# Re-planned PSUM banks and engine schedules for the layer-0 FFN, with the last K/V steps' weight splits moved earlier

A Trainium2 kernel in raw Bass, reviewed for correctness before it was run.

## The reference

~~~python
import numpy as np
import jax
import jax.numpy as jnp
def _softmax(x, axis=-1):
    return jax.nn.softmax(x, axis=axis)
def _gelu(x):
    return jax.nn.gelu(x, approximate=True)
def _silu(x):
    return jax.nn.silu(x)
def _sigmoid(x):
    return jax.nn.sigmoid(x)
def _layernorm(x, axis=-1, eps=1e-05):
    m = jnp.mean(x, axis=axis, keepdims=True)
    v = jnp.var(x, axis=axis, keepdims=True)
    return (x - m) / jnp.sqrt(v + eps)
def _scatter_add(tgt, idx, src, axis=0):
    return tgt.at[idx].add(src)
def _segment_sum(src, seg, n):
    return jax.ops.segment_sum(src, seg, n)
kernel_name = 'mk_xattn_ffn_d2_seqx_r4_9ff374'
def setup_inputs(seed: int=0):
    np.random.seed(seed)
    _w = jnp.asarray
    def _rec_inputs():
        import jax
        import jax.numpy as jnp
        _rk = jax.random.key(seed)
        x = -0.000125 + 0.9999 * jax.random.normal(jax.random.fold_in(_rk, 1), (2, 512, 1024), jnp.float32)
        _lenS = 512 - jax.random.randint(jax.random.fold_in(_rk, 7), (2,), 0, max(1, 512 // 4) + 1, jnp.int32)
        _lenS2 = 1024 - jax.random.randint(jax.random.fold_in(_rk, 8), (2,), 0, max(1, 1024 // 4) + 1, jnp.int32)
        _ctx_4096P = jax.random.normal(jax.random.fold_in(_rk, 11), (2, 16, 1024), jnp.float32)
        _ctx_4096c = jax.random.dirichlet(jax.random.fold_in(_rk, 511), 0.3 * jnp.ones((16,), jnp.float32), (2, 1024))
        _ctx_4096t = jnp.einsum('bsk,bkd->bsd', _ctx_4096c, _ctx_4096P)
        _ctx_4096t = _ctx_4096t * jax.lax.rsqrt(jnp.mean(jnp.square(_ctx_4096t)) + 1e-12) * 0.953939
        ctx_4096 = -5.72187e-05 + 0.999849 * (_ctx_4096t + 0.3 * jax.random.normal(jax.random.fold_in(_rk, 611), (2, 1024, 1024), jnp.float32))
        _validS = jnp.arange(512)[None, :] < _lenS[:, None]
        _validS2 = jnp.arange(1024)[None, :] < _lenS2[:, None]
        _causal = jnp.tril(jnp.ones((512, 512), dtype=bool))
        mask_BxSxS2_ff0 = jnp.where(jnp.ones((2, 512, 1024), dtype=bool), 0.0, -1000000000.0).astype(jnp.float32)
        return (x, ctx_4096, mask_BxSxS2_ff0)
    x, ctx_4096, mask_BxSxS2_ff0 = _rec_inputs()
    def _L0_xattn_setup():
        import jax, jax.numpy as jnp
        import numpy as np
        QMIN = 0.0
        QMAX = 255.0
        def fake_quant(x, scale, zp):
            s = scale.reshape(())
            z = zp.reshape(())
            q = jnp.clip(jnp.round(x / s + z), QMIN, QMAX)
            return (q - z) * s
        key = jax.random.key(seed)
        k1, k2 = jax.random.split(key)
        B, M, K, N = (4, 512, 1024, 1024)
        x1 = jax.random.normal(k1, (B, M, K), dtype=jnp.float32)
        x2 = jax.random.normal(k2, (B, K, N), dtype=jnp.float32)
        x1_scale = jnp.full((1,), 8.0 / 255.0, dtype=jnp.float32)
        x1_zp = jnp.full((1,), 128.0, dtype=jnp.float32)
        x2_scale = jnp.full((1,), 8.0 / 255.0, dtype=jnp.float32)
        x2_zp = jnp.full((1,), 128.0, dtype=jnp.float32)
        return {'x1': x1, 'x2': x2, 'x1_scale': x1_scale, 'x1_zp': x1_zp, 'x2_scale': x2_scale, 'x2_zp': x2_zp}
    _L0_xattn_all = _L0_xattn_setup()
    _L0_xattn_in = {k: v for k, v in _L0_xattn_all.items() if k in ('x1_scale', 'x1_zp', 'x2_scale', 'x2_zp')}
    del _L0_xattn_all
    def _L0_ffn_setup():
        import jax, jax.numpy as jnp
        import numpy as np
        IMAGE_START_POS = 34
        Q_START = IMAGE_START_POS + 144 + 1
        Q_END = -1
        LORA_ALPHA = 32
        LORA_RANK = 16
        SCALING = LORA_ALPHA / LORA_RANK
        key = jax.random.key(seed)
        ks = jax.random.split(key, 7)
        B_, S, D, O, E, R = (4, 512, 1024, 1024, 8, LORA_RANK)
        s = 0.02
        return {'x': jax.random.normal(ks[0], (B_, S, D), jnp.float32), 'W': jax.random.normal(ks[1], (O, D), jnp.float32) * s, 'b': jax.random.normal(ks[2], (O,), jnp.float32) * s, 'A': jax.random.normal(ks[3], (E, R, D), jnp.float32) * s, 'B': jax.random.normal(ks[4], (E, O, R), jnp.float32) * s, 'router_W': jax.random.normal(ks[5], (E, D), jnp.float32) * s, 'router_b': jax.random.normal(ks[6], (E,), jnp.float32) * s}
    _L0_ffn_all = _L0_ffn_setup()
    _L0_ffn_in = {k: v for k, v in _L0_ffn_all.items() if k in ('W', 'b', 'A', 'B', 'router_W', 'router_b')}
    del _L0_ffn_all
    def _L1_xattn_setup():
        import jax, jax.numpy as jnp
        import numpy as np
        BS, SEQ, D_MODEL = (4, 256, 1024)
        N_Q_HEADS, N_KV_HEADS, D_K, D_V = (32, 8, 128, 128)
        ROPE_BASE = 10000.0
        def _rotate_half(x):
            x1, x2 = jnp.split(x, 2, axis=-1)
            return jnp.concatenate([-x2, x1], axis=-1)
        def _apply_rope(x, pos0):
            d = x.shape[-1]
            seq = x.shape[2]
            inv_freq = 1.0 / ROPE_BASE ** (jnp.arange(0, d, 2, dtype=jnp.float32) / d)
            pos = (pos0 + jnp.arange(seq)).astype(jnp.float32)
            ang = pos[:, None] * inv_freq[None, :]
            cos = jnp.concatenate([jnp.cos(ang), jnp.cos(ang)], axis=-1)
            sin = jnp.concatenate([jnp.sin(ang), jnp.sin(ang)], axis=-1)
            return x * cos[None, None] + _rotate_half(x) * sin[None, None]
        key = jax.random.key(seed)
        ks = jax.random.split(key, 8)
        w_scale = 0.02
        return {'query': jax.random.normal(ks[0], (BS, SEQ, D_MODEL), dtype=jnp.float32), 'key': jax.random.normal(ks[1], (BS, SEQ, D_MODEL), dtype=jnp.float32), 'value': jax.random.normal(ks[2], (BS, SEQ, D_MODEL), dtype=jnp.float32), 'mask': jnp.zeros((BS, SEQ, SEQ), dtype=jnp.float32), 'wq': jax.random.normal(ks[3], (D_MODEL, N_Q_HEADS * D_K), dtype=jnp.float32) * w_scale, 'wk': jax.random.normal(ks[4], (D_MODEL, N_KV_HEADS * D_K), dtype=jnp.float32) * w_scale, 'wv': jax.random.normal(ks[5], (D_MODEL, N_KV_HEADS * D_V), dtype=jnp.float32) * w_scale, 'wo': jax.random.normal(ks[6], (N_Q_HEADS * D_V, D_MODEL), dtype=jnp.float32) * w_scale, 'curr_seq_pos': 0}
    _L1_xattn_all = _L1_xattn_setup()
    _L1_xattn_in = {k: v for k, v in _L1_xattn_all.items() if k in ('wq', 'wk', 'wv', 'wo')}
    del _L1_xattn_all
    def _L1_ffn_setup():
        import jax, jax.numpy as jnp
        import numpy as np
        NUM_EXPERTS = 4
        HIDDEN = 1024
        RANK = 8
        ALPHA = 8.0
        SCALE = ALPHA / RANK
        key = jax.random.key(seed)
        ks = jax.random.split(key, 6)
        B, T, H, E, R = (4, 1024, HIDDEN, NUM_EXPERTS, RANK)
        x = jax.random.normal(ks[0], (B, T, H), dtype=jnp.float32)
        W_up = jax.random.normal(ks[1], (H, H), dtype=jnp.float32) / np.sqrt(H)
        gate_w = jax.random.normal(ks[2], (E, H), dtype=jnp.float32) / np.sqrt(H)
        expert_bias = jnp.zeros((E,), dtype=jnp.float32)
        lora_A = jax.random.normal(ks[3], (E, R, H), dtype=jnp.float32) / np.sqrt(H)
        lora_B = jax.random.normal(ks[4], (E, H, R), dtype=jnp.float32) * 0.01
        return {'x': x, 'W_up': W_up, 'gate_w': gate_w, 'expert_bias': expert_bias, 'lora_A': lora_A, 'lora_B': lora_B}
    _L1_ffn_all = _L1_ffn_setup()
    _L1_ffn_in = {k: v for k, v in _L1_ffn_all.items() if k in ('W_up', 'gate_w', 'expert_bias', 'lora_A', 'lora_B')}
    del _L1_ffn_all
    return {'x': x, 'ctx_4096': ctx_4096, 'mask_BxSxS2_ff0': mask_BxSxS2_ff0, 'L0_xattn_x1_scale': _L0_xattn_in['x1_scale'], 'L0_xattn_x1_zp': _L0_xattn_in['x1_zp'], 'L0_xattn_x2_scale': _L0_xattn_in['x2_scale'], 'L0_xattn_x2_zp': _L0_xattn_in['x2_zp'], 'L0_ffn_W': _L0_ffn_in['W'], 'L0_ffn_b': _L0_ffn_in['b'], 'L0_ffn_A': _L0_ffn_in['A'], 'L0_ffn_B': _L0_ffn_in['B'], 'L0_ffn_router_W': _L0_ffn_in['router_W'], 'L0_ffn_router_b': _L0_ffn_in['router_b'], 'L1_xattn_wq': _L1_xattn_in['wq'], 'L1_xattn_wk': _L1_xattn_in['wk'], 'L1_xattn_wv': _L1_xattn_in['wv'], 'L1_xattn_wo': _L1_xattn_in['wo'], 'L1_ffn_W_up': _L1_ffn_in['W_up'], 'L1_ffn_gate_w': _L1_ffn_in['gate_w'], 'L1_ffn_expert_bias': _L1_ffn_in['expert_bias'], 'L1_ffn_lora_A': _L1_ffn_in['lora_A'], 'L1_ffn_lora_B': _L1_ffn_in['lora_B']}
def reference(x, ctx_4096, mask_BxSxS2_ff0, L0_xattn_x1_scale, L0_xattn_x1_zp, L0_xattn_x2_scale, L0_xattn_x2_zp, L0_ffn_W, L0_ffn_b, L0_ffn_A, L0_ffn_B, L0_ffn_router_W, L0_ffn_router_b, L1_xattn_wq, L1_xattn_wk, L1_xattn_wv, L1_xattn_wo, L1_ffn_W_up, L1_ffn_gate_w, L1_ffn_expert_bias, L1_ffn_lora_A, L1_ffn_lora_B):
    import jax
    import jax.numpy as jnp
    def _L0_xattn_ref(x1, x2, x1_scale, x1_zp, x2_scale, x2_zp):
        import jax, jax.numpy as jnp
        import numpy as np
        QMIN = 0.0
        QMAX = 255.0
        def fake_quant(x, scale, zp):
            s = scale.reshape(())
            z = zp.reshape(())
            q = jnp.clip(jnp.round(x / s + z), QMIN, QMAX)
            return (q - z) * s
        q1 = fake_quant(x1, x1_scale, x1_zp)
        q2 = fake_quant(x2, x2_scale, x2_zp)
        return jnp.matmul(q1, q2)
    def _L0_ffn_ref(x, W, b, A, B, router_W, router_b):
        import jax, jax.numpy as jnp
        import numpy as np
        IMAGE_START_POS = 34
        Q_START = IMAGE_START_POS + 144 + 1
        Q_END = -1
        LORA_ALPHA = 32
        LORA_RANK = 16
        SCALING = LORA_ALPHA / LORA_RANK
        x_q = x[:, Q_START:Q_END, :]
        q = x_q.mean(axis=1)
        logits = q @ router_W.T + router_b
        routing = jax.nn.softmax(logits, axis=-1)
        base = x @ W.T + b
        t = jnp.einsum('bsd,erd->bser', x, A)
        lora = jnp.einsum('bser,eor,be->bso', t, B, routing) * SCALING
        return base + lora
    def _L1_xattn_ref(query, key, value, mask, wq, wk, wv, wo, curr_seq_pos):
        import jax, jax.numpy as jnp
        import numpy as np
        BS, SEQ, D_MODEL = (4, 256, 1024)
        N_Q_HEADS, N_KV_HEADS, D_K, D_V = (32, 8, 128, 128)
        ROPE_BASE = 10000.0
        def _rotate_half(x):
            x1, x2 = jnp.split(x, 2, axis=-1)
            return jnp.concatenate([-x2, x1], axis=-1)
        def _apply_rope(x, pos0):
            d = x.shape[-1]
            seq = x.shape[2]
            inv_freq = 1.0 / ROPE_BASE ** (jnp.arange(0, d, 2, dtype=jnp.float32) / d)
            pos = (pos0 + jnp.arange(seq)).astype(jnp.float32)
            ang = pos[:, None] * inv_freq[None, :]
            cos = jnp.concatenate([jnp.cos(ang), jnp.cos(ang)], axis=-1)
            sin = jnp.concatenate([jnp.sin(ang), jnp.sin(ang)], axis=-1)
            return x * cos[None, None] + _rotate_half(x) * sin[None, None]
        bs, sq, _ = query.shape
        n_groups = N_Q_HEADS // N_KV_HEADS
        q = (query @ wq).reshape(bs, sq, N_Q_HEADS, D_K).transpose((0, 2, 1, 3))
        sk = key.shape[1]
        k = (key @ wk).reshape(bs, sk, N_KV_HEADS, 1, D_K)
        k = jnp.repeat(k, n_groups, axis=3).reshape(bs, sk, N_Q_HEADS, D_K).transpose((0, 2, 1, 3))
        v = (value @ wv).reshape(bs, sk, N_KV_HEADS, 1, D_V)
        v = jnp.repeat(v, n_groups, axis=3).reshape(bs, sk, N_Q_HEADS, D_V).transpose((0, 2, 1, 3))
        scale = jnp.sqrt(jnp.float32(D_K))
        q = _apply_rope(q, curr_seq_pos)
        k = _apply_rope(k, curr_seq_pos)
        raw = jnp.einsum('bhqd,bhkd->bhqk', q, k) / scale
        masked = raw + mask[:bs, None, curr_seq_pos:curr_seq_pos + sq, :sk]
        attn = jax.nn.softmax(masked, axis=-1)
        out = jnp.einsum('bhqk,bhkd->bhqd', attn, v)
        out = out.transpose((0, 2, 1, 3)).reshape(bs, sq, N_Q_HEADS * D_V)
        return out @ wo
    def _L1_ffn_ref(x, W_up, gate_w, expert_bias, lora_A, lora_B):
        import jax, jax.numpy as jnp
        import numpy as np
        NUM_EXPERTS = 4
        HIDDEN = 1024
        RANK = 8
        ALPHA = 8.0
        SCALE = ALPHA / RANK
        B, T, H = x.shape
        E = gate_w.shape[0]
        x_flat = x.reshape(-1, H)
        logits = x_flat @ gate_w.T + expert_bias
        top1 = jnp.argmax(logits, axis=-1)
        one_hot = jax.nn.one_hot(top1, E, dtype=x_flat.dtype)
        base_out = jnp.einsum('bth,oh->bto', x, W_up)
        z = jnp.einsum('nh,erh->ner', x_flat, lora_A)
        d = jnp.einsum('ner,ehr->neh', z, lora_B) * SCALE
        delta = jnp.einsum('neh,ne->nh', d, one_hot)
        return base_out + delta.reshape(B, T, H)
    x = x + _L0_xattn_ref(_layernorm(x, axis=-1), ctx_4096, L0_xattn_x1_scale, L0_xattn_x1_zp, L0_xattn_x2_scale, L0_xattn_x2_zp)
    x = x + _L0_ffn_ref(_layernorm(x, axis=-1), L0_ffn_W, L0_ffn_b, L0_ffn_A, L0_ffn_B, L0_ffn_router_W, L0_ffn_router_b)
    x = x + _L1_xattn_ref(_layernorm(x, axis=-1), ctx_4096, ctx_4096, mask_BxSxS2_ff0, L1_xattn_wq, L1_xattn_wk, L1_xattn_wv, L1_xattn_wo, 0)
    x = x + _L1_ffn_ref(_layernorm(x, axis=-1), L1_ffn_W_up, L1_ffn_gate_w, L1_ffn_expert_bias, L1_ffn_lora_A, L1_ffn_lora_B)
    return x
_drawn_inputs = setup_inputs
def setup_inputs(seed=0):
    import zlib
    import numpy as np
    out = dict(_drawn_inputs(seed))
    spreads = {'L1_ffn_expert_bias': (0.0, 2.0)}
    factors = {'L0_ffn_b': 24.141,
     'L0_ffn_A': 8.0,
     'L0_ffn_B': 8.0,
     'L0_ffn_router_W': 8.0,
     'L0_ffn_router_b': 8.0,
     'L1_xattn_wq': 8.0,
     'L1_xattn_wk': 8.0,
     'L1_xattn_wv': 3.705,
     'L1_xattn_wo': 3.743,
     'L1_ffn_gate_w': 8.0,
     'L1_ffn_lora_A': 8.0,
     'L1_ffn_lora_B': 8.0}
    for name, (base, spread) in spreads.items():
        noise = np.random.default_rng([zlib.crc32(name.encode()), seed]).standard_normal(out[name].shape)
        drawn = base * np.exp(spread * noise) if base else spread * noise
        out[name] = jnp.asarray(drawn.astype(out[name].dtype))
    for name, factor in factors.items():
        out[name] = (out[name] * factor).astype(out[name].dtype)
    return out
~~~

## The kernel before

This version passed the check below.

Parts that the change does not touch are left out, as marked.

~~~python
from contextlib import ExitStack
import concourse.bass as bass
from concourse import mybir
F32 = mybir.dt.float32
F32R = mybir.dt.float32r
BF16 = mybir.dt.bfloat16
F16 = mybir.dt.float16
I32 = mybir.dt.int32
ALU = mybir.AluOpType
ACT = mybir.ActivationFunctionType
AX = mybir.AxisListType.X
MAGIC = 12582912.0
EPS = 1e-5
LOWEST = -3.4028234663852886e38
class Signal:
    def __init__(self, nc, ctx, name, order, step=1):
        self.sem = ctx.enter_context(nc.semaphore(name))
        self.step = step
        self.value = {key: (n + 1) * step for n, key in enumerate(order)}
        self.last = len(order) * step
    def __getitem__(self, key):
        return self.value[key]
# ... lines 23 to 33 left out
RAW = (
    "w0:0 c0:1 c1:2 w1:0 c2:1 c3:2 c4:0 c5:1 c6:2 c7:0 w2:1 x0:2 w3:0 w4:1 x1:2 w5:0 x2:2 w6:1 x3:2 w7:0 x4:2 w8:1 "
    "x5:2 w9:0 x6:2 w10:1 x7:2 w11:0 w12:1 x8:2 w13:0 w14:1 x9:2 w15:0 w16:1 c8:2 w17:0 c9:1 c10:2 c11:1 c12:2 c13:0 "
    "c14:1 c15:2 w18:0 w19:1 x10:2 w20:0 w21:1 x11:2 w22:0 x12:2 w23:1 x13:2 w24:0 x14:2 w25:1 x15:2 w26:0 w27:1 "
    "w28:0 w29:1 w30:0 c16:2 w31:1 w32:0 c18:2 c17:1 c19:0 w33:1 c20:2 c21:0 c22:1 c23:2"
)
RAW_SLOT = {key: int(slot) for key, slot in (one.split(":") for one in RAW.split())}
RAW_ORDER = list(RAW_SLOT)
RAW_BEFORE = {}
for _slot in range(3):
    _in = [key for key in RAW_ORDER if RAW_SLOT[key] == _slot]
    RAW_BEFORE.update(zip(_in[1:], _in))
SPLIT_ORDER = (
    ["w0", "c0", "c1", "w1", "c2", "c3", "c4", "c5", "c6", "c7"] + [f"w{n}" for n in range(2, 17)]
    + ["c8", "c9", "c10", "w17", "c11", "c12", "c13", "c14", "c15"] + [f"w{n}" for n in range(18, 32)]
    + ["c16", "w32", "c17", "c18", "c19", "w33", "c20", "c21", "c22", "c23"]
)
LO_ON_POOL = [f"w{n}" for n in range(4, 32, 2) if n != 18]
LO_ON_DVE = [key for key in SPLIT_ORDER if key not in LO_ON_POOL]
KS = [s for s in range(64) if s // 2 % 2 == 1]
VS = [s for s in range(64) if s // 2 % 2 == 0]
KV_BANKS = [0, 1, 2, 3, 6]
LNS = (
    [("x", i) for i in range(8)] + [("f", i) for i in range(6)] + [("h", 0), ("h", 1), ("h", 2), ("f", 6), ("h", 3),
    ("f", 7), ("h", 4), ("h", 5), ("h", 6), ("h", 7)] + [("y", i) for i in range(8)]
)
LN_AT = {key: n for n, key in enumerate(LNS)}
TEMP = {("x", i): (0, 1, 2, 0)[i % 4] for i in range(8)}
TEMP.update({("f", i): (0, 1, 2, 0, 2, 0, 1, 0)[i] for i in range(8)})
TEMP.update({("h", i): (1, 3, 2, 3, 1, 3, 0, 2)[i] for i in range(8)})
TEMP.update({("r", 0): 1, ("r", 1): 2})
L0_TEMP = [1, 2, 1, 2, 1, 2, 1, 2]
L0_BANKS = [7, 4, 5]
FFN_BANKS = [[0, 1], [2, 6]] + [[3, 0], [1, 2]] * 3
W_ORDER = [("q", n) for n in range(8)]
for _p in range(1, 65):
    if _p < 61:
        W_ORDER += [("q", 2 * _p + 6), ("o", _p + 1, 0), ("o", _p + 1, 1), ("q", 2 * _p + 7)]
    else:
        W_ORDER += [("o", _p + 1, 0), ("o", _p + 1, 1)]
W_AT = {key: n for n, key in enumerate(W_ORDER)}
W_SLOT = [n % 4 if n < 250 else 2 + n % 2 for n in range(len(W_ORDER))]
W_BEFORE = {n: max([m for m in range(n) if W_SLOT[m] == W_SLOT[n]], default=None) for n in range(len(W_ORDER))}
UP_AT = {(62, 2): 0, (62, 3): 1, (63, 0): 2, (63, 1): 3, (63, 2): 4, (63, 3): 5, (64, 0): 6, (64, 1): 7}
UP_LOAD_AT = {(62, 0): 0, (62, 1): 1, (62, 2): 2, (62, 3): 3, (63, 0): 4, (63, 1): 5, (63, 2): 6, (63, 3): 7}
def build_in(nc, ctx, A, out):
    def alloc(stack, name, shape, dt=F32):
        return stack.enter_context(nc.sbuf_tensor(name, shape, dt))
    def signal(name, order, step=1):
        return Signal(nc, ctx, name, list(order), step)
    ps = ctx.enter_context(nc.psum_tensor("ps", [128, 8, 512], F32))
    k_d = nc.dram_tensor("k_scratch", [16, 128, 2, 1024], F32, kind="Internal").ap()
    v_d = nc.dram_tensor("v_scratch", [16, 128, 2, 1024], F16, kind="Internal").ap()
    h_d = nc.dram_tensor("h_scratch", [2, 128, 8, 2, 512], F32, kind="Internal").ap()
    x2_d = nc.dram_tensor("x2_scratch", [8, 128, 1024], F32, kind="Internal").ap()
    x3_d = nc.dram_tensor("x3_scratch", [8, 128, 1024], F32, kind="Internal").ap()
    def bank(b):
        return ps[:, b, :]
    def pair(b):
        return fl(ps[:, b:b + 2, :])
    identf = alloc(ctx, "identf", [128, 128])
    sm = alloc(ctx, "sm", [128, 4, 20])
# ... lines 96 to 234 left out
    def steps():
        for s in range(64):
            if s % 32 == 0:
                yield [0 + s, 1 + s, 2 + s, 3 + s]
            elif s % 32 > 3:
                yield [s]
    def group_order(group):
# ... lines 242 to 250 left out
    X_NORM_AT = {0: 0, 8: 1, 12: 2, 16: 3, 25: 4, 36: 5, 40: 6, 44: 7}
    X_QUANTISE_AT = {6: 0, 10: 1, 14: 2, 18: 3, 26: 4, 38: 5, 42: 6, 46: 7}
    A_TURN_AT = {9: 0, 14: 1, 18: 2, 22: 3, 29: 4, 41: 5, 45: 6, 50: 7}
    C_LOAD_AT = {4: 1, 6: 2, 8: 3, 10: 4, 12: 5, 14: 6, 16: 7, 20: 8, 24: 9, 38: 11, 40: 12, 42: 13, 44: 14, 46: 15}
    C_QUANTISE_AT = {0: 0, 5: 1, 7: 2, 9: 3, 11: 4, 13: 5, 15: 6, 17: 7, 25: 8, 27: 9, 37: 10, 39: 11, 41: 12, 43: 13,
                     45: 14, 47: 15}
    L0_AT = {24: 0, 53: 1}
    FFN_NORM_AT = {49: 0, 55: 1, 57: 2, 59: 3}
    FFN_TURN_AT = {56: 0, 59: 1}
    BIAS_AT = {56: 0, 57: 1, 60: 2, 61: 3}
# ... lines 261 to 298 left out
    v_l0 = signal("v_l0", [(b, n, j) for b in range(2) for n in range(8) for j in range(2)])
    v_h2 = signal("v_h2", range(8))
    v_rt = signal("v_rt", [(b, j) for b in range(2) for j in range(8)])
    v_ts = signal("v_ts", range(2))
    v_tl = signal("v_tl", range(2))
    v_x2 = signal("v_x2", [(i, nh) for i in range(8) for nh in range(2)])
    v_qr = signal("v_qr", heads)
    v_max = signal("v_max", range(256))
# ... lines 307 to 367 left out
    def lo_done(e, key):
        if key[0] == "x":
            e.wait_ge(v_bq.sem, v_bq[key])
        elif key in LO_ON_DVE:
            e.wait_ge(v_lo.sem, v_lo[key])
        else:
# ... lines 374 to 377 left out
    def sync_program(e):
# ... lines 379 to 407 left out
        for group in steps():
# ... lines 409 to 433 left out
            if s == 60:
                load_raw("w32")
                load_raw("c18")
            if s == 62:
                load_raw("c17")
            if s == 55:
                e.wait_ge(v_l0.sem, v_l0[1, 7, 1])
# ... lines 441 to 448 left out
            if s == 63:
                load_raw("c19")
            if s - 1 in KS:
                store(s - 1)
# ... lines 453 to 457 left out
        for c in range(21, 24):
            load_raw(f"c{c}")
        def store_x2(i):
            e.wait_ge(v_x2.sem, v_x2[i, 1])
            e.dma_start(x2_d[i], x_tile(i)).then_inc(d_x[i].sem, 16)
        def store_h(tile):
# ... lines 464 to 484 left out
                if G > 0:
                    e.wait_ge(t_av.sem, t_av[4 * (G - 1) + 3])
                e.dma_start_transpose(vsb[:, :, :], v_d[G].rearrange("p a b -> p (a b)")).then_inc(d_v.sem, 16)
        def turn_p(n):
            H, i = n // 4, n % 4
            e.wait_ge(v_pl.sem, v_pl[n])
            if H > 1:
                e.wait_ge(t_av.sem, t_av[H - 2])
            e.dma_start_transpose(pT[:, H % 2, :, i * 128:i * 128 + 128], pp[:, n % 3, :]).then_inc(d_pt[i].sem, 16)
        def load_mask(b, i):
            e.dma_start(mask[:, i, :], A["mask"][b * 4 + i]).then_inc(d_m[i].sem, 16)
        def load_x3(i):
            e.wait_ge(d_xs[i % 4].sem, d_xs[i % 4][i // 4])
            if i >= 3:
                e.wait_ge(v_y.sem, v_y[i - 3, 1])
            e.dma_start(x3[:, i % 3, :], x3_d[i]).then_inc(d_x3[i % 3].sem, 16)
        def load_up(k):
            if k > 2:
                e.wait_ge(p_up.sem, p_up[k - 3])
            elif k == 0:
                e.wait_ge(p_wlo.sem, p_wlo[W_AT["o", 62, 1]])
            elif k == 1:
                e.wait_ge(p_qlo.sem, p_qlo.last)
            else:
                e.wait_ge(v_qr.sem, v_qr.last)
            e.dma_start(raw3(k), A["up"][k]).then_inc(d_r3[k % 3].sem, 16)
        store_x2(0)
        store_x2(1)
        store_h(0)
        store_x2(2)
        store_h(1)
        store_h(2)
        store_x2(3)
        store_h(3)
        store_x2(4)
        for i in range(4):
            e.wait_ge(d_x[i].sem, d_x[i]["store"])
        e.wait_ge(v_h.sem, v_h["h", 3])
        load_h(0, 0)
        e.wait_ge(t_kv.sem, t_kv[63])
        weights_split(e)
        load_w(("q", 0))
        store_h(4)
        store_x2(5)
        load_h(0, 1)
        load_w(("q", 1))
        store_h(5)
        store_x2(6)
        load_w(("q", 2))
        e.wait_ge(v_h.sem, v_h["h", 5])
        for i in (4, 5):
            e.wait_ge(d_x[i].sem, d_x[i]["store"])
        load_h(0, 2)
        for n in range(3, 6):
            load_w(("q", n))
        store_h(6)
        store_x2(7)
        e.wait_ge(v_h.sem, v_h["h", 7])
        e.wait_ge(p_xb.sem, p_xb[7])
        for i in (6, 7):
            e.wait_ge(d_x[i].sem, d_x[i]["store"])
# ... lines 546 to 618 left out
    def tensor_program(e):
# ... lines 620 to 652 left out
        def l0_product(b):
# ... lines 654 to 663 left out
            for n in range(8):
                i, nh = n // 2, n % 2
                if n in (1, 2):
                    e.wait_ge(v_ctab.sem, v_ctab[b, n - 1])
                elif n:
                    e.wait_ge(v_l0.sem, v_l0[b, n - 3, 0])
                for k in range(8):
                    m = e.matmul(bank(L0_BANKS[n % 3]), a1T[:, k, i * 128:i * 128 + 128], bq[:, k, nh * 512:nh * 512 + 512],
                                 start=k == 0, stop=k == 7)
                m.then_inc(t_l0.sem, 1)
        def turn_tile(key, bk):
            e.wait_ge(v_h.sem, v_h[key])
            for j in range(8):
                m = e.transpose(ps[:, bk + j // 4, j % 4 * 128:j % 4 * 128 + 128], temp(key)[:, j * 128:j * 128 + 128],
                                identf[:, :])
            m.then_inc(t_htr.sem, 1)
        def ffn_turn(tile):
            if 0 < tile < 4 or tile > 4:
                e.wait_ge(v_h2.sem, v_h2[tile - 1])
            elif tile == 0:
                e.wait_ge(d_const["identf"].sem, 16)
                e.wait_ge(v_l0.sem, v_l0[1, 7, 0])
            else:
                e.wait_ge(v_x2.sem, v_x2[1, 1])
                e.wait_ge(v_ts.sem, v_ts[0])
            turn_tile(("f", tile), 4 if tile < 4 else 6)
        def h_turn(tile):
            if tile:
                e.wait_ge(v_klo.sem, v_klo[tile - 1, 1])
            else:
                e.wait_ge(v_h2.sem, v_h2[3])
            turn_tile(("h", tile), 4)
        def router_end(b):
            e.wait_ge(v_rt.sem, v_rt[b, 2])
            if b == 0:
                e.wait_ge(d_const["rw"].sem, 16)
                e.wait_ge(d_const["rb"].sem, 16)
                e.wait_ge(a_a1T.sem, a_a1T[7])
            else:
                e.wait_ge(v_h2.sem, v_h2[7])
            for k in range(8):
                m = e.matmul(ps[:, 7 - b, 0:8], temp(("r", b))[:, k * 128:k * 128 + 128], small[:, 64 + k * 8:72 + k * 8],
                             start=k == 0, stop=k == 7)
            m.then_inc(t_rt.sem, 1)
        for group in steps():
            s = group[0]
            if s in L0_AT:
                l0_product(L0_AT[s])
            kv_products(group)
            if s in A_TURN_AT:
                a_turn(A_TURN_AT[s])
            if s in FFN_TURN_AT:
                ffn_turn(FFN_TURN_AT[s])
        def lora_t(b):
            if b == 0:
                e.wait_ge(a_hi.sem, a_hi["w32"])
                e.wait_ge(v_lo.sem, v_lo["w32"])
                e.wait_ge(v_l0.sem, v_l0[1, 6, 0])
                e.wait_ge(v_rt.sem, v_rt[0, 3])
            e.wait_ge(v_h2.sem, v_h2[4 * b + 3])
            for k in range(8):
                m = mm3(e, bank(7), wh[:, 0, k * 128:k * 128 + 128], wl[:, 0, k * 128:k * 128 + 128], h2h[:, k, :],
                        h2l[:, k, :], k == 0, k == 7)
            m.then_inc(t_lt.sem, 1)
        def ffn_main(tile, k, nh, bk):
            i = tile % 4
            m = mm3(e, bank(bk), h2h[:, k, i * 128:i * 128 + 128], h2l[:, k, i * 128:i * 128 + 128],
                    slot(16 + k, 0)[:, nh * 512:nh * 512 + 512], slot(16 + k, 1)[:, nh * 512:nh * 512 + 512], k == 0, False)
            if k == 7:
                m.then_inc(t_fm.sem, 1)
        def ffn_half(tile, nh):
            if (tile, nh) == (2, 0):
                e.wait_ge(v_kr.sem, v_kr[63])
            elif tile < 4:
                e.wait_ge(v_x2.sem, v_x2[{(2, 1): (0, 0), (3, 0): (0, 1), (3, 1): (1, 0)}[tile, nh]])
            else:
                e.wait_ge(v_x2.sem, v_x2[tile - 2, nh])
            e.wait_ge(v_h2.sem, v_h2[tile])
            for k in range(8):
                ffn_main(tile, k, nh, FFN_BANKS[tile][nh])
        def ffn_end(tile):
            b, i = tile // 4, tile % 4
            if i == 0:
                e.wait_ge(v_tl.sem, v_tl[b])
            if tile == 0:
                e.wait_ge(a_hi.sem, a_hi["w33"])
                e.wait_ge(v_lo.sem, v_lo["w33"])
            for nh in range(2):
                mm3(e, bank(FFN_BANKS[tile][nh]), ts_sb[:, 0, i * 128:i * 128 + 128], ts_sb[:, 1, i * 128:i * 128 + 128],
                    wh[:, 1, nh * 512:nh * 512 + 512], wl[:, 1, nh * 512:nh * 512 + 512], False, True
                    ).then_inc(t_fl.sem, 1)
        e.wait_ge(v_h2.sem, v_h2[1])
        e.wait_ge(v_klo.sem, v_klo[61])
        for k in range(9):
            if k < 8:
                e.wait_ge(a_hi.sem, a_hi[f"c{16 + k}"])
                lo_done(e, f"c{16 + k}")
            if k == 1:
                e.wait_ge(v_kr.sem, v_kr[62])
            if k in (2, 5):
                ffn_turn(2 + k // 5)
            if k == 8:
                router_end(0)
            for i in range(2):
                for nh in range(2):
                    if 0 <= k - i < 8:
                        ffn_main(i, k - i, nh, FFN_BANKS[i][nh])
        lora_t(0)
        ffn_half(2, 0)
        ffn_end(0)
        ffn_end(1)
        ffn_half(2, 1)
        ffn_turn(4)
        h_turn(0)
        ffn_end(2)
        ffn_half(3, 0)
        h_turn(1)
        ffn_turn(5)
        ffn_half(3, 1)
        h_turn(2)
        ffn_turn(6)
        ffn_end(3)
        ffn_half(4, 0)
        ffn_half(4, 1)
        h_turn(3)
        ffn_turn(7)
        ffn_half(5, 0)
        lora_t(1)
        router_end(1)
        ffn_half(5, 1)
        ffn_end(4)
        ffn_end(5)
        ffn_half(6, 0)
        h_turn(4)
        ffn_half(6, 1)
        ffn_end(6)
        h_turn(5)
        ffn_half(7, 0)
        ffn_half(7, 1)
        h_turn(6)
        ffn_end(7)
        def q_part(H, w, bk=5):
            if w % 2 == 0:
                n = W_AT["q", 2 * H + w // 2]
                e.wait_ge(p_wlo.sem, p_wlo[n])
            if H % 32 == 0 or H == 1 or (H == 33 and w == 0):
                e.wait_ge(d_h[w].sem, d_h[w][H // 32])
            if w == 0 and H > 2:
                e.wait_ge(v_qr.sem, v_qr[H - 1])
            elif w == 0 and H == 2:
                e.wait_ge(v_klo.sem, v_klo[7, 1])
            for k in (2 * w, 2 * w + 1):
                sl = (2 * H + k // 4) % 3
                c = k % 4 * 128
                m = mm3(e, bank(bk), wqh[:, sl, c:c + 128], wql[:, sl, c:c + 128], hT(k, 0), hT(k, 1), k == 0, k == 7)
            m.then_inc(t_q.sem, 1)
        def scores(n):
            H, i = n // 4, n % 4
            G, o = H // 4, H % 2
            if i == 0:
                e.wait_ge(p_qlo.sem, p_qlo[H])
                if H % 4 == 0:
                    e.wait_ge(d_k[G % 2].sem, d_k[G % 2][G])
            if n < 2:
                e.wait_ge(v_x2.sem, v_x2[7, n])
            else:
                e.wait_ge(v_max.sem, v_max[n - 2])
            for nh in range(2):
                m = mm3(e, bank(n % 2 * 2 + nh), qsb[:, o, 0, i * 128:i * 128 + 128], qsb[:, o, 1, i * 128:i * 128 + 128],
                        ksb[:, G % 2, 0, nh * 512:nh * 512 + 512], ksb[:, G % 2, 1, nh * 512:nh * 512 + 512], True, True)
            m.then_inc(t_s.sem, 1)
        def values(H):
            for i in range(4):
                e.wait_ge(d_pt[i].sem, d_pt[i][H])
            if H % 4 == 0:
                e.wait_ge(d_v.sem, d_v[H // 4])
            if H == 0:
                e.wait_ge(v_klo.sem, v_klo[7, 0])
            else:
                e.wait_ge(v_olo.sem, v_olo[H - 1])
            for k in range(8):
                m = mm3(e, bank(4), vsb[:, k, :], vsb[:, 8 + k, :],
                        pT[:, H % 2, k, :], pT[:, H % 2, 8 + k, :], k == 0, k == 7)
            m.then_inc(t_av.sem, 1)
        def wo_part(q, i):
            if not has_wo(q):
                return
            j, nh = (q - 2) // 2, q % 2
            if i == 0:
                e.wait_ge(p_wlo.sem, p_wlo[W_AT["o", q, 1]])
                e.wait_ge(v_olo.sem, v_olo[2 * j + 1])
            if q == 2 and i < 2:
                e.wait_ge(v_qr.sem, v_qr[1 - i])
            elif i < 2:
                e.wait_ge(v_xa.sem, v_xa[q - 1, i + 2])
            else:
# ... lines 860 to 892 left out
        def main3(i, k, nh, bk):
# ... lines 894 to 898 left out
            if k == 0:
                if i > 1:
                    e.wait_ge(v_y.sem, v_y[i - 2, nh])
                elif i == 0:
                    e.wait_ge(v_max.sem, v_max.last)
                elif nh == 0:
                    e.wait_ge(v_olo.sem, v_olo.last)
                else:
# ... lines 907 to 909 left out
        for w in (0, 1):
            if w == 0:
                e.wait_ge(v_h2.sem, v_h2[7])
            q_part(0, w, 7)
        e.wait_ge(v_rt.sem, v_rt[1, 3])
        for w in (0, 1):
            q_part(1, w, 6)
        h_turn(7)
        q_part(0, 2, 7)
        q_part(1, 2, 6)
# ... lines 920 to 971 left out
    def vector_program(e):
# ... lines 973 to 1006 left out
        R = small[:, 0:8]
        def kv_end(s):
            o = s % 2
            e.wait_ge(t_kv.sem, t_kv[s])
# ... lines 1011 to 1078 left out
        def ffn_norm(tile):
            before = {3: ("f", 0), 4: ("f", 2), 5: ("f", 3), 6: ("h", 0), 7: ("h", 2)}.get(tile)
            if before:
                if before == ("f", 2):
                    e.wait_ge(t_htr.sem, t_htr["f", 2])
                elif before == ("h", 2):
                    e.wait_ge(t_htr.sem, t_htr["f", 5])
                else:
# ... lines 1087 to 1090 left out
        def ffn_lo(tile):
            bk, i = 4 if tile < 4 else 6, tile % 4
            e.wait_ge(a_h2.sem, a_h2[tile])
            tt(h2l[:, :, i * 128:i * 128 + 128], pair(bk).rearrange("p (k t) -> p k t", k=8),
               f32(h2h[:, :, i * 128:i * 128 + 128]), ALU.subtract).then_inc(v_h2.sem, 1)
        def router(b):
            e.wait_ge(v_h2.sem, v_h2[4 * b + 3])
            e.tensor_reduce(small[:, 8:16], f32(h2h[:, :, 179:511]), AX, ALU.add)
            e.tensor_reduce(small[:, 16:24], f32(h2l[:, :, 179:511]), AX, ALU.add).then_inc(v_rt.sem, 1)
# ... lines 1100 to 1106 left out
            e.tensor_copy(temp(("r", b)).rearrange("p (k m) -> p k m", k=8),
                          small[:, 8:16].unsqueeze(2).broadcast_to([128, 8, 128])).then_inc(v_rt.sem, 1)
        def router_end(b):
            e.wait_ge(t_rt.sem, t_rt[b])
            e.scalar_tensor_tensor(out=small[:, 16:24], in0=ps[:, 7 - b, 0:8], scalar=1.0 / 332.0, in1=small[:, 40:48],
# ... lines 1112 to 1122 left out
        def lora_scale(b):
# ... lines 1124 to 1129 left out
            tt(ts_sb[:, 1, :], u_sb[:, 0, :], f32(ts_sb[:, 0, :]), ALU.subtract).then_inc(v_tl.sem, 1)
        def ffn_end(tile):
            x = x_tile(tile)
            for nh in range(2):
                xs = x[:, nh * 512:nh * 512 + 512]
                e.wait_ge(t_fl.sem, t_fl[tile, nh])
                if nh == 0:
                    e.wait_ge(p_xb.sem, p_xb[tile])
                tt(xs, bank(FFN_BANKS[tile][nh]), xs, ALU.add).then_inc(v_x2.sem, 1)
            before = {0: ("r", 0), 2: ("f", 4), 3: ("h", 1), 4: ("f", 6), 5: ("h", 3), 6: ("f", 7), 7: ("r", 1)}.get(tile)
            if before == ("r", 0):
                e.wait_ge(t_rt.sem, t_rt[0])
            elif before == ("r", 1):
                e.wait_ge(t_rt.sem, t_rt[1])
            elif before:
                e.wait_ge(t_htr.sem, t_htr[before])
            if tile == 6:
                e.wait_ge(t_htr.sem, t_htr["f", 7])
            e.wait_ge(v_x2.sem, v_x2[tile, 1])
            layernorm(("h", tile), x, temp(("h", tile))).then_inc(v_h.sem, 1)
        def h_lo(tile):
# ... lines 1151 to 1162 left out
        e.tensor_scalar(scal[:, 9:10], scal[:, 6:7], scal[:, 7:8], 1024.0, ALU.mult, ALU.mult).then_inc(v_scal.sem, 1)
        e.wait_ge(v_scal.sem, v_scal[1])
        for group in steps():
            s = group[0]
            for r in halves_done(s):
                v_end(r)
            if s in L0_AT:
                l0_end(L0_AT[s])
            if s == 32:
                for c in range(12, 16):
                    split_lo(f"c{c}")
            if len(group) > 1:
                split_lo("w2" if s == 0 else "w18")
                kv_end(s)
                kv_end(s + 1)
                kv_end(s + 2)
                v_end(s)
                v_end(s + 1)
                split_lo("w3" if s == 0 else "w19")
                kv_end(s + 3)
            elif s == 30:
                kv_end(s)
                split_lo("c9")
                split_lo("c10")
            elif s == 31:
                split_lo("w17")
                kv_end(s)
                split_lo("c11")
            elif s == 63:
                split_lo("c17")
                split_lo("c18")
                kv_end(s)
            else:
                kv_end(s)
                if s % 4 == 3 or s == 61:
                    split_lo(f"w{s // 2 + 2}")
                if s == 29:
                    split_lo("c8")
                if s == 59:
                    split_lo("c16")
            if s in X_NORM_AT:
                x_norm(X_NORM_AT[s])
            if s in C_QUANTISE_AT:
                c_quantise(C_QUANTISE_AT[s])
            if s in X_QUANTISE_AT:
                x_quantise(X_QUANTISE_AT[s])
            if s - 1 in FFN_TURN_AT:
                ffn_lo(FFN_TURN_AT[s - 1])
            if s in FFN_NORM_AT:
                ffn_norm(FFN_NORM_AT[s])
        for key in ("c19", "w33", "c20"):
            split_lo(key)
        ffn_lo(2)
        split_lo("c21")
        split_lo("c22")
        ffn_lo(3)
        split_lo("c23")
        router(0)
        ffn_norm(4)
        router_end(0)
        ffn_norm(5)
        lora_scale(0)
        ffn_end(0)
        ffn_end(1)
        ffn_lo(4)
        h_lo(0)
        ffn_end(2)
        ffn_norm(6)
        h_lo(1)
        ffn_lo(5)
        h_lo(2)
        ffn_lo(6)
        ffn_end(3)
        ffn_norm(7)
        h_lo(3)
        ffn_lo(7)
        router(1)
        router_end(1)
        lora_scale(1)
        ffn_end(4)
        h_lo(4)
        ffn_end(5)
        h_lo(5)
        ffn_end(6)
        h_lo(6)
        ffn_end(7)
        h_lo(7)
        def q_end(H, bk=5):
            e.wait_ge(t_q.sem, t_q[H, 3])
            if H == 0:
                e.wait_ge(d_const["cosq"].sem, 16)
                e.wait_ge(d_const["sinq"].sem, 16)
                e.wait_ge(t_fl.sem, t_fl.last)
            else:
                e.wait_ge(p_qlo.sem, p_qlo[H - 1])
            rope(bank(bk), cosq[:, :], sinq[:, :], ua[:, :], ta[:, :]).then_inc(v_qr.sem, 1)
        def scores_max(n):
            H, i = n // 4, n % 4
            c = st[:, H % 4, :]
            e.wait_ge(t_s.sem, t_s[n])
            if H % 32 == 0:
# ... lines 1264 to 1383 left out
    def scalar_program(e):
        def split_hi(key):
            n, r = int(key[1:]), RAW_SLOT[key]
            e.wait_ge(d_raw[r].sem, d_raw[r][key])
# ... lines 1388 to 1391 left out
            e.copy(split_dst(key, 0), raw[:, r, :]).then_inc(a_hi.sem, 1)
        def kv_end(s):
            o = s % 2
            if s in KS:
# ... lines 1396 to 1398 left out
                e.copy(khl[:, o, 0, :], u_sb[:, o, :]).then_inc(a_khi.sem, 1)
            elif o == 1:
                e.wait_ge(v_sc.sem, v_sc[s // 4, 6])
                for r in (s - 1, s):
                    if r > 3:
                        e.wait_ge(d_vhl[r % 2].sem, d_vhl[r % 2][r - 4])
                    e.activation(vhl(r % 2, 0), bank(KV_BANKS[r % 5]), ACT.Copy, scale=vsc[:, 21:22]).then_inc(a_vh.sem, 1)
        def root(key):
            n = LN_AT[key]
            c = sm[:, n % 4, :]
# ... lines 1409 to 1421 left out
        def ffn_hi(tile):
            bk, i = 4 if tile < 4 else 6, tile % 4
            e.wait_ge(t_htr.sem, t_htr["f", tile])
            if tile == 0:
                e.wait_ge(t_l0.sem, t_l0.last)
            elif tile > 3:
                e.wait_ge(t_fm.sem, t_fm[tile - 4, 1])
            e.copy(h2h[:, :, i * 128:i * 128 + 128], pair(bk).rearrange("p (k t) -> p k t", k=8)).then_inc(a_h2.sem, 1)
        def router_exp(b):
            e.wait_ge(v_rt.sem, v_rt[b, 5])
            e.activation(small[:, 24:32], small[:, 16:24], ACT.Exp, bias=small[:, 33:34],
                         accum_out=small[:, 34:35]).then_inc(a_rt.sem, 1)
        def lora_hi(b):
            e.wait_ge(v_ts.sem, v_ts[b])
            if b:
                e.wait_ge(t_fl.sem, t_fl[3, 1])
            else:
                for o in range(2):
                    e.wait_ge(d_vhl[o].sem, d_vhl[o].last)
            e.copy(ts_sb[:, 0, :], u_sb[:, 0, :]).then_inc(a_ts.sem, 1)
        def h_hi(tile):
            e.wait_ge(t_htr.sem, t_htr["h", tile])
            for j in range(2):
                e.wait_ge(d_khl[j].sem, d_khl[j][(tile - 1, 1) if tile else 62 + j])
                e.copy(khl[:, j, 0, :], bank(4 + j)).then_inc(a_khi.sem, 1)
        for key in SPLIT_ORDER[:10]:
            split_hi(key)
        for group in steps():
            s = group[0]
            if s == 32:
                for c in range(12, 16):
                    split_hi(f"c{c}")
            if len(group) > 1:
                split_hi("w2" if s == 0 else "w18")
                split_hi("w3" if s == 0 else "w19")
            elif s == 30:
                split_hi("c9")
                split_hi("c10")
            elif s == 31:
                split_hi("w17")
                split_hi("c11")
            elif s == 63:
                for c in range(17, 20):
                    split_hi(f"c{c}")
            elif s % 2:
                split_hi(f"w{s // 2 + 2}" if s < 61 else "w32")
            if s in A_TURN_AT:
                a_end(A_TURN_AT[s])
            for r in group:
                kv_end(r)
            if s == 29:
                split_hi("c8")
            if s == 59:
                split_hi("c16")
            if s in X_NORM_AT:
                root(("x", X_NORM_AT[s]))
            if s - 1 in X_QUANTISE_AT:
                row_sum(X_QUANTISE_AT[s - 1])
            if s - 1 in FFN_TURN_AT:
                ffn_hi(FFN_TURN_AT[s - 1])
            if s in FFN_NORM_AT:
                root(("f", FFN_NORM_AT[s]))
        split_hi("w33")
        split_hi("c20")
        split_hi("c21")
        ffn_hi(2)
        split_hi("c22")
        split_hi("c23")
        ffn_hi(3)
        root(("f", 4))
        router_exp(0)
        root(("f", 5))
        lora_hi(0)
        def split_w(key):
            n = W_AT[key]
            e.wait_ge(d_ar[W_SLOT[n]].sem, d_ar[W_SLOT[n]][n])
            if key[0] == "q":
                if key[1] == 0:
                    weights_split(e)
                if key[1] > 2:
                    m = key[1] - 3
                    e.wait_ge(t_q.sem, t_q[m // 2, 1 if m % 2 == 0 else 3])
            elif key[1] > 3:
                e.wait_ge(t_wo.sem, t_wo[key[1] - 2, 3])
            e.copy(w_dst(key, 0), araw[:, W_SLOT[n], :]).then_inc(a_whi.sem, 1)
        root(("h", 0))
        root(("h", 1))
        ffn_hi(4)
        h_hi(0)
        root(("h", 2))
        root(("f", 6))
        h_hi(1)
        ffn_hi(5)
        h_hi(2)
        ffn_hi(6)
        root(("h", 3))
        root(("f", 7))
        h_hi(3)
        ffn_hi(7)
        router_exp(1)
        lora_hi(1)
        root(("h", 4))
        split_w(("q", 0))
        h_hi(4)
        root(("h", 5))
        split_w(("q", 1))
        h_hi(5)
        root(("h", 6))
        split_w(("q", 2))
        h_hi(6)
        root(("h", 7))
        split_w(("q", 3))
        h_hi(7)
        def q_hi(H):
            e.wait_ge(p_qu.sem, p_qu[H])
            if H > 1:
                e.wait_ge(t_s.sem, t_s[4 * H - 5])
            e.copy(qsb[:, H % 2, 0, :], ua[:, :]).then_inc(a_qhi.sem, 1)
        def exp(n):
            H, i = n // 4, n % 4
            P = psb[:, n % 3, :]
            c = st[:, H % 4, :]
            e.wait_ge(v_nmax.sem, v_nmax[n])
            e.activation(P, P, ACT.Exp, bias=c[:, 4 + i:5 + i], accum_out=c[:, 8 + i:9 + i]).then_inc(a_exp.sem, 1)
# ... lines 1546 to 1579 left out
        for p in range(66):
# ... lines 1581 to 1584 left out
            for w in range(4):
# ... lines 1586 to 1592 left out
                if (p, w) in UP_AT:
                    k = UP_AT[p, w]
                    e.wait_ge(d_r3[k % 3].sem, d_r3[k % 3][k])
                    if k < 5:
                        e.wait_ge(t_q.sem, t_q.last)
                    elif k == 5:
                        e.wait_ge(t_s.sem, t_s[239])
                    else:
# ... lines 1601 to 1607 left out
                if p == 64 and w == 1:
                    root(("y", 1))
                if p == 65 and w in (1, 3):
                    gate_copy(w // 2)
            if p + 2 < 64:
                q_hi(p + 2)
            if p == 63:
                o_hi(62)
                root(("y", 0))
            if p == 64:
                e.wait_ge(d_const["lb"].sem, 16)
                e.wait_ge(t_av.sem, t_av.last)
                e.copy(lbh[:, :], lbr[:, :]).then_inc(a_lb.sem, 1)
        for i in range(8):
            if 1 <= i < 7:
                root(("y", i + 1))
                h4_hi(i + 1)
            e.wait_ge(t_z.sem, t_z[i])
# ... lines 1626 to 1630 left out
    def gpsimd_program(e):
        def split_lo(key):
            e.wait_ge(a_hi.sem, a_hi[key])
            e.tensor_tensor(split_dst(key, 1), raw[:, RAW_SLOT[key], :], f32(split_dst(key, 0)),
                            ALU.subtract).then_inc(p_lo.sem, 1)
        def kv_end(s):
            if s not in KS:
                return
# ... lines 1639 to 1649 left out
        for group in steps():
            for s in group:
                if s % 4 == 1 and s % 32 > 1 and s < 60:
                    split_lo(f"w{s // 2 + 2}")
                kv_end(s)
                if s in BIAS_AT:
                    bias(BIAS_AT[s])
# ... lines 1657 to 1699 left out
def kernel(**inp):
# ... lines 1701 to 1715 left out
    cos, sin = np.cos(ang.astype(np.float64)), np.sin(ang.astype(np.float64))
    root = float(np.sqrt(np.float32(128.0)))
    cosk = np.concatenate([cos, cos], 0).astype(np.float32)
    sink = np.concatenate([sin, -sin], 0).astype(np.float32)
    cosq = (np.concatenate([cos, cos], 0)[:, :512] / root).astype(np.float32)
    sinq = (np.concatenate([sin, -sin], 0)[:, :512] / root).astype(np.float32)
    scal = np.concatenate([f[n].reshape(1) for n in
                           ("L0_xattn_x1_scale", "L0_xattn_x1_zp", "L0_xattn_x2_scale", "L0_xattn_x2_zp")])
    onehot = np.zeros((128, 8), np.float32)
    onehot[np.arange(128), np.arange(128) // 16] = 1
    rb = np.concatenate([np.tile(f["L0_ffn_router_b"][None, :], (128, 1)), onehot], 1)
    eb = np.concatenate([np.tile(f["L1_ffn_expert_bias"][None, :], (128, 1)), np.ones((128, 4), np.float32)], 1)
    arrays = {
# ... lines 1729 to 1735 left out
        "scal": np.tile(scal[None, :], (128, 1)),
# ... lines 1737 to 1740 left out
        "bias": np.tile(f["L0_ffn_b"][None, :], (128, 1)),
# ... lines 1742 to 1751 left out
    aps = {k[3:]: nc.dram_tensor(k, v.shape, mybir.dt.from_np(v.dtype), kind="ExternalInput").ap()
           for k, v in arrays.items()}
    o = nc.dram_tensor("out_0", (8, 128, 1024), F32, kind="ExternalOutput").ap()
# ... lines 1755 to 1758 left out
~~~

## The change

The layer-0 FFN tiles get new PSUM banks, so that tile 2 uses banks 3 and 4 and later tiles alternate between 0/1 and 2/3. This lets the tensor engine run more main products before it needs an earlier tile drained. The transposes, layernorm tails and stores on the other engines are reordered to match. The splits of `c17` and `c18` move from step 63 to step 62, so the FFN weights are ready sooner.

~~~diff
--- before.py
+++ after.py
@@ -63,9 +63,9 @@
 TEMP.update({("h", i): (1, 3, 2, 3, 1, 3, 0, 2)[i] for i in range(8)})
 TEMP.update({("r", 0): 1, ("r", 1): 2})
 L0_TEMP = [1, 2, 1, 2, 1, 2, 1, 2]
 L0_BANKS = [7, 4, 5]
-FFN_BANKS = [[0, 1], [2, 6]] + [[3, 0], [1, 2]] * 3
+FFN_BANKS = [[0, 1], [2, 6], [3, 4]] + [[0, 1], [2, 3]] * 2 + [[0, 1]]
 W_ORDER = [("q", n) for n in range(8)]
 for _p in range(1, 65):
     if _p < 61:
         W_ORDER += [("q", 2 * _p + 6), ("o", _p + 1, 0), ("o", _p + 1, 1), ("q", 2 * _p + 7)]
@@ -509,13 +509,13 @@
                 e.wait_ge(v_qr.sem, v_qr.last)
             e.dma_start(raw3(k), A["up"][k]).then_inc(d_r3[k % 3].sem, 16)
         store_x2(0)
         store_x2(1)
+        store_x2(2)
         store_h(0)
-        store_x2(2)
         store_h(1)
+        store_x2(3)
         store_h(2)
-        store_x2(3)
         store_h(3)
         store_x2(4)
         for i in range(4):
             e.wait_ge(d_x[i].sem, d_x[i]["store"])
@@ -690,9 +690,9 @@
         def h_turn(tile):
             if tile:
                 e.wait_ge(v_klo.sem, v_klo[tile - 1, 1])
             else:
-                e.wait_ge(v_h2.sem, v_h2[3])
+                e.wait_ge(v_x2.sem, v_x2[2, 1])
             turn_tile(("h", tile), 4)
         def router_end(b):
             e.wait_ge(v_rt.sem, v_rt[b, 2])
             if b == 0:
@@ -733,12 +733,13 @@
                 m.then_inc(t_fm.sem, 1)
         def ffn_half(tile, nh):
             if (tile, nh) == (2, 0):
                 e.wait_ge(v_kr.sem, v_kr[63])
-            elif tile < 4:
-                e.wait_ge(v_x2.sem, v_x2[{(2, 1): (0, 0), (3, 0): (0, 1), (3, 1): (1, 0)}[tile, nh]])
-            else:
-                e.wait_ge(v_x2.sem, v_x2[tile - 2, nh])
+            elif (tile, nh) == (2, 1):
+                e.wait_ge(v_h2.sem, v_h2[3])
+            else:
+                e.wait_ge(v_x2.sem, v_x2[{(3, 0): (0, 0), (3, 1): (0, 1), (4, 0): (1, 0), (4, 1): (2, 0)}.get(
+                    (tile, nh), (tile - 2, nh))])
             e.wait_ge(v_h2.sem, v_h2[tile])
             for k in range(8):
                 ffn_main(tile, k, nh, FFN_BANKS[tile][nh])
         def ffn_end(tile):
@@ -761,30 +762,29 @@
             if k == 1:
                 e.wait_ge(v_kr.sem, v_kr[62])
             if k in (2, 5):
                 ffn_turn(2 + k // 5)
-            if k == 8:
-                router_end(0)
             for i in range(2):
                 for nh in range(2):
                     if 0 <= k - i < 8:
                         ffn_main(i, k - i, nh, FFN_BANKS[i][nh])
+        router_end(0)
+        ffn_half(2, 0)
         lora_t(0)
-        ffn_half(2, 0)
+        ffn_half(2, 1)
         ffn_end(0)
         ffn_end(1)
-        ffn_half(2, 1)
         ffn_turn(4)
-        h_turn(0)
         ffn_end(2)
         ffn_half(3, 0)
+        h_turn(0)
+        ffn_half(3, 1)
         h_turn(1)
         ffn_turn(5)
-        ffn_half(3, 1)
+        ffn_end(3)
+        ffn_half(4, 0)
         h_turn(2)
         ffn_turn(6)
-        ffn_end(3)
-        ffn_half(4, 0)
         ffn_half(4, 1)
         h_turn(3)
         ffn_turn(7)
         ffn_half(5, 0)
@@ -824,9 +824,9 @@
                 e.wait_ge(p_qlo.sem, p_qlo[H])
                 if H % 4 == 0:
                     e.wait_ge(d_k[G % 2].sem, d_k[G % 2][G])
             if n < 2:
-                e.wait_ge(v_x2.sem, v_x2[7, n])
+                e.wait_ge(v_x2.sem, v_x2[7 - n, 1])
             else:
                 e.wait_ge(v_max.sem, v_max[n - 2])
             for nh in range(2):
                 m = mm3(e, bank(n % 2 * 2 + nh), qsb[:, o, 0, i * 128:i * 128 + 128], qsb[:, o, 1, i * 128:i * 128 + 128],
@@ -1187,12 +1187,12 @@
             elif s == 31:
                 split_lo("w17")
                 kv_end(s)
                 split_lo("c11")
-            elif s == 63:
+            elif s == 62:
+                kv_end(s)
                 split_lo("c17")
                 split_lo("c18")
-                kv_end(s)
             else:
                 kv_end(s)
                 if s % 4 == 3 or s == 61:
                     split_lo(f"w{s // 2 + 2}")
@@ -1224,16 +1224,16 @@
         lora_scale(0)
         ffn_end(0)
         ffn_end(1)
         ffn_lo(4)
+        ffn_end(2)
         h_lo(0)
-        ffn_end(2)
         ffn_norm(6)
         h_lo(1)
         ffn_lo(5)
+        ffn_end(3)
         h_lo(2)
         ffn_lo(6)
-        ffn_end(3)
         ffn_norm(7)
         h_lo(3)
         ffn_lo(7)
         router(1)
@@ -1456,14 +1456,16 @@
                 split_hi("w3" if s == 0 else "w19")
             elif s == 30:
                 split_hi("c9")
                 split_hi("c10")
+            elif s == 62:
+                split_hi("c17")
+                split_hi("c18")
             elif s == 31:
                 split_hi("w17")
                 split_hi("c11")
             elif s == 63:
-                for c in range(17, 20):
-                    split_hi(f"c{c}")
+                split_hi("c19")
             elif s % 2:
                 split_hi(f"w{s // 2 + 2}" if s < 61 else "w32")
             if s in A_TURN_AT:
                 a_end(A_TURN_AT[s])
@@ -1506,16 +1508,16 @@
             e.copy(w_dst(key, 0), araw[:, W_SLOT[n], :]).then_inc(a_whi.sem, 1)
         root(("h", 0))
         root(("h", 1))
         ffn_hi(4)
+        root(("h", 2))
         h_hi(0)
-        root(("h", 2))
         root(("f", 6))
         h_hi(1)
         ffn_hi(5)
+        root(("h", 3))
         h_hi(2)
         ffn_hi(6)
-        root(("h", 3))
         root(("f", 7))
         h_hi(3)
         ffn_hi(7)
         router_exp(1)
~~~

## The check

The check is the build for the chip, then a run in the instruction-level simulator with its race detector on. The run must end, and the outputs must be finite and agree with the reference within bounds. The ways it can end:

A. it passes
B. a data race: two accesses to the same memory (SBUF, PSUM or DRAM) that nothing orders, a PSUM bank conflict among them
C. a semaphore race: a wait that different increments can meet, or an increment or clear that is not ordered with a wait and can change what the wait sees
D. deadlock or hang: instructions wait on each other for ever, whether the build finds the cycle, the simulator stops, or the run times out
E. NaN or inf turns up in an output or on the way
F. wrong values: finite, but they differ from the reference by more than the check allows
G. a read of memory that was never written or still holds another tile's data, or an access out of bounds
H. the build refuses the kernel: no space, an operand or instruction that the hardware rules do not allow, or a check of the builder such as low-precision accumulation
I. the chip stops the program with an error

## The review, before the run

**Split sequence on the vector engine (least trusted).** `v_lo` appears to count in `LO_ON_DVE` order. `SPLIT_ORDER` has 58 keys and 13 go to Pool, so the vector engine owns 45. The tail values are c16=36, w32=37, c17=38, c18=39, c19=40, w33=41, c20=42, c21=43, c22=44, c23=45.

The vector branch `elif s == 63` became `elif s == 62`, so step 63 now falls into the `else`. That branch runs `kv_end(s)` and then `if s % 4 == 3 or s == 61: split_lo(f"w{s // 2 + 2}")`. Here 63 % 4 is 3 and 63 // 2 + 2 is 33, so it issues `split_lo("w33")`. After the loop, `for key in ("c19", "w33", "c20")` issues it again.

The engine now makes 46 increments. The first w33 split brings the count to 40, c19 to 41, the second w33 to 42 and c20 to 43. Every wait from c19 onward is met one split early:

- `load_raw("c21")` refills raw slot 0 after c19. Its `lo_done` wait for 40 is met by the first w33 split, while the vector engine has yet to read c19 from that slot. Sync has no other visible wait that covers this read. The DMA write and the vector read are unordered.
- In the FFN loop at k = 3, `lo_done(e, "c19")` also passes at 40. The tensor engine may then read `slot(19, 1)` while the vector engine writes it. c20 to c23 have the same fault.
- `load_raw("c22")` refills raw slot 1 after w33 and passes at 41, with the second w33 split still to read that slot. `ffn_end(0)` may likewise read `wl[:, 1]` during the rewrite.

All `v_lo` increments come from one in-order engine, so this is not an ambiguous semaphore. The slots already hold earlier data, so there is no unwritten read. The numbers may even come out right, since a DMA takes about 2 µs to land, but nothing enforces that.

**Does the extra split hang?** It waits for `a_hi["w33"]`. Scalar reaches `split_hi("w33")` after c19 and `kv_end(63)`. The w33 load needs c17 finished, which happens at step 62. The vector's own `kv_end(63)` comes before the extra split. No cycle is visible, and surplus increments only release waits.

**Scalar splits.** The order is c16 at 59, w32 at 61, c17 and c18 at 62, c19 at 63, then w33. It still matches `SPLIT_ORDER`. The scalar `elif s % 2` chain keeps a branch for 63, so w32 is not duplicated there.

**PSUM banks.** These close:
- (2,0) in bank 3 waits for `v_kr[63]`, whose bank is `KV_BANKS[3]` = 3.
- (2,1) in bank 4 waits for `v_h2[3]`, the last read of the f3 transpose.
- `h_turn(0)` reuses banks 4 and 5 after `v_x2[2, 1]`.
- Tile 3 waits for tile 0's two drains. (4,0) waits for (1,0), and (4,1) in bank 3 waits for (2,0). Tiles 5 to 7 wait on `tile - 2`, which holds the same banks.
- `ffn_turn(4)` in banks 6 and 7 waits for `v_x2[1, 1]` and `v_ts[0]`.
- Scores 0 (banks 0/1) wait for tile 7, and scores 1 (banks 2/3) for tile 6, through `v_x2[7 - n, 1]`.
- No other group opens in bank 4 between `ffn_half(2, 1)` and `ffn_end(2)`, so its accumulation is not cleared.

**Reordered FFN signals.** Transposes still run f4, h0, h1, f5, h2, f6, h3, f7. Layernorms and roots still run h0, h1, h2, f6, h3, f7. The `t_fm`, `t_fl`, `v_x2` and `v_klo` orders are unchanged.

**FFN deadlock.** Vector `ffn_end(2)` precedes `h_lo(0)`, and the tensor engine's `h_turn(0)` needs exactly that drain. Scalar `root(("h", 2))` precedes `h_hi(0)`. Sync stores x2 tile 2 before h tile 0, and x2 tile 3 before h tile 2. No cycle was found.

**Buffers and numerics.** `ffn_hi(4)` overwrites `h2h` only after `t_htr["f", 4]`, which the tensor engine issues after `lora_t(0)`. No shape, dtype or formula changes.

Chances: A 4%, B 82%, C 3%, D 5%, E 1%, F 3%, G 1%, H 1%, I 0%.

Forecast: B

## The result

The version failed with a data race.

~~~text
RaceCondition: Single-core race (core 0)
WRITE(wl) without proper synchronization with prior op WRITE(wl) which is DVE instruction #506, but this WRITE is only synchronized with DVE instructions through #505.
Prior Instruction I-13660 : DVE TensorTensor wait:S[a_hi]>=54 out=[dt.float32r@wl_set+1024:[[2048, 128], [1, 1024]]] in=[dt.float32@raw_set+1024:[[3072, 128], [1, 1024]], dt.float32@wh_set+1024:[[2048, 128], [1, 1024]]] op=AluOpType.subtract  update:S[v_lo]++1
Current Instruction I-13664 : DVE TensorTensor wait:S[a_hi]>=54 out=[dt.float32r@wl_set+1024:[[2048, 128], [1, 1024]]] in=[dt.float32@raw_set+1024:[[3072, 128], [1, 1024]], dt.float32@wh_set+1024:[[2048, 128], [1, 1024]]] op=AluOpType.subtract  update:S[v_lo]++1
~~~

## The repair

A later version passed the same check. Against the failing version:

~~~diff
--- before.py
+++ after.py
@@ -767,21 +767,21 @@
                 for nh in range(2):
                     if 0 <= k - i < 8:
                         ffn_main(i, k - i, nh, FFN_BANKS[i][nh])
         router_end(0)
         ffn_half(2, 0)
         lora_t(0)
         ffn_half(2, 1)
         ffn_end(0)
         ffn_end(1)
-        ffn_turn(4)
         ffn_end(2)
         ffn_half(3, 0)
+        ffn_turn(4)
         h_turn(0)
         ffn_half(3, 1)
         h_turn(1)
         ffn_turn(5)
         ffn_end(3)
         ffn_half(4, 0)
         h_turn(2)
         ffn_turn(6)
         ffn_half(4, 1)
@@ -1188,19 +1188,19 @@
                 split_lo("w17")
                 kv_end(s)
                 split_lo("c11")
             elif s == 62:
                 kv_end(s)
                 split_lo("c17")
                 split_lo("c18")
             else:
                 kv_end(s)
-                if s % 4 == 3 or s == 61:
+                if s % 4 == 3 and s < 62 or s == 61:
                     split_lo(f"w{s // 2 + 2}")
                 if s == 29:
                     split_lo("c8")
                 if s == 59:
                     split_lo("c16")
             if s in X_NORM_AT:
                 x_norm(X_NORM_AT[s])
             if s in C_QUANTISE_AT:
                 c_quantise(C_QUANTISE_AT[s])
~~~

## Which parts matter

Each of these was run through the same check:

- only the part of the repair at lines 776 to 779 (from `ffn_turn(4)`) of the failing version: failed with a data race, as before
- only the part of the repair at lines 1197 to 1197 (from `if s % 4 == 3 or s == 61:`) of the failing version: passed the check

## Why

**The fault.** The change turned the vector engine's branch for the last step into one for the step before it. The line `elif s == 63:` became `elif s == 62:`, and step 63 then had no branch of its own. It fell into the `else`, which runs `kv_end(s)` and then tests `if s % 4 == 3 or s == 61:`.

For s = 63 the test is true, because 63 % 4 = 3. The index is 63 // 2 + 2 = 33, so the line `split_lo(f"w{s // 2 + 2}")` splits `w33`. Right after the loop, `for key in ("c19", "w33", "c20"):` splits `w33` again.

**How the message comes about.** The two instructions in the report are these two splits.

- Both wait for `S[a_hi]>=54`. Counting `SPLIT_ORDER` gives c16 = 49, w32 = 50, c17 = 51, c18 = 52, c19 = 53 and w33 = 54.
- Both read `raw_set+1024`, with three slots of 1024 to a row. That is slot 1, and `RAW` holds `w33:1`.
- Both write `wl_set+1024`. That is `wl[:, 1]`, which `ffn_end(0)` reads after waiting for `w33`.

No step table names 63 or 62 in a way that adds vector work after the first split. In the code shown, only the split of `c19` stands between the two. Both splits wait on `a_hi` at the same value, and between them the vector engine does not wait for the first one's own `v_lo` increment. The tool says that the later write is ordered only through DVE instruction #505, one short of the earlier write, #506. Two writes to the same bytes are therefore unordered, even though one engine issues both.

**What else the extra split does.** The vector engine owns 45 of the 58 keys, but it now makes 46 increments of `v_lo`. If `v_lo` counts in `LO_ON_DVE` order (its declaration is left out), then from the first `w33` split on, the count runs one ahead of the table: c19 is expected at 40, and that first split supplies it. Waits for c19 and later keys can pass one split early. The checker stopped at the earlier pair, so whether it would have reported these is not run.

**The repair.** The new condition `if s % 4 == 3 and s < 62 or s == 61:` drops step 63 and no other step. The extra split is gone and `v_lo` again counts 45 in the order of the table. Run alone, this line passed the check. It is a cure rather than a way to quiet the checker, because it removes the instruction that should not exist and adds no wait around it.

The move of `ffn_turn(4)` on the tensor engine has nothing to do with the fault. Run alone, it still failed with a data race, and the other line passed without it. The new PSUM banks and the reordered FFN schedule passed as the change left them, with only that condition repaired.

**Not settled.** The body of the vector engine's `split_lo` is left out, and its waits are known from the message only. What instruction #505 is, and whether the failing version would have given wrong numbers, no run shows.

## On a chip

Harm is possible, by the code: the double write alone stores the same difference twice while raw slot 1 and `wh` hold, but the shifted `v_lo` count could let TensorE read a weight's low part before it is written, or let a load overwrite a raw slot that a split still has to read. That depends on timing and was not run on a chip. For same-engine order the Trainium skill's page "VectorE: DVE Perf Modes" reports stale reads between consecutive DVE ops with no semaphore, which one intervening DVE op removed, but it gives no measurement of two writes.

## The review in hindsight

The forecast was right, and so was the cause. The deciding step was to follow step 63 into the `else`: "Here 63 % 4 is 3 and 63 // 2 + 2 is 33, so it issues `split_lo("w33")`." The review then found the second split in the tail loop and counted 46 increments against 45 keys.

There are two flaws. First, it looked for the race only between engines: the refill of a raw slot against a vector read, and a TensorE read against a vector write. It never named the pair the tool reported, the two `w33` splits writing the same part of `wl`. It noted that "All `v_lo` increments come from one in-order engine" and used this to dismiss a semaphore race, but did not ask whether that engine's two writes were themselves ordered. Comparing the two splits would have pointed to it: same destination and nothing visible between them that waits for the first.

Second, one of the cross-engine pairs it listed does not hold. `ffn_end(0)` cannot read `wl[:, 1]` during the rewrite: before it, the tensor engine has waited for c23 at 45, and the second `w33` split is increment 42 of the same in-order engine. The other pairs follow from the count, but no run shows them reported. The refill pairs also rest on the waits in `load_raw`, whose body is left out.

## What to carry to other kernels

When a special case in an `if`/`elif` chain moves to another trip, evaluate the general branch for the trip that lost its case. Count each key across the loop and the code after it: one duplicate both repeats a write and shifts every later wait on a semaphore that counts by position. Two writes by the vector engine to the same bytes also need an order the checker can see; in this run, its issue order was not enough.
